# A change to a kernel

A Trainium2 kernel in Tile for eight cores. Each change is traced through the code before it is run; then its result is given, and at the end why.

## The inputs

From the reference program:

~~~python
kernel_name = 'mk_sandwich_d1_jaxref_r8_81556a'
~~~

The reference program's inputs, by name, type and shape, before any split over the cores:

~~~text
L0_attn_hidden_states: bfloat16 [8, 256, 512]
L0_attn_w_in: bfloat16 [1284, 512]
L0_attn_conv_w: bfloat16 [768, 4]
L0_attn_conv_b: bfloat16 [768]
L0_attn_A_log: bfloat16 [4]
L0_attn_D: bfloat16 [4]
L0_attn_dt_bias: bfloat16 [4]
L0_attn_w_out: bfloat16 [512, 512]
L0_attn_ln1_w: bfloat16 [512]
L0_attn_ln2_w: bfloat16 [512]
L0_attn_gate_w: bfloat16 [1792, 512]
L0_attn_up_w: bfloat16 [1792, 512]
L0_attn_down_w: bfloat16 [512, 1792]
L0_ffn_W_up: bfloat16 [512, 512]
L0_ffn_gate_w: bfloat16 [4, 512]
L0_ffn_expert_bias: bfloat16 [4]
L0_ffn_lora_A: bfloat16 [4, 8, 512]
L0_ffn_lora_B: bfloat16 [4, 512, 8]
~~~

## The kernel

This version passes the check below.

~~~python
import math
from contextlib import ExitStack
from concourse import mybir
from concourse.kernels.custom_comms.operand import get_peer_info
from concourse.libnrt import PhysicalAddress
from concourse.replica_groups import logical_to_physical_core_id
F32 = mybir.dt.float32
BF = mybir.dt.bfloat16
H16 = mybir.dt.float16
AF = mybir.ActivationFunctionType
OP = mybir.AluOpType
ET = mybir.EngineType
GROUPS = [list(range(8))]
EPS = 1e-5
DT_SCALE = 2.0 ** -8
Y_SCALE = 2.0 ** -7
O_SCALE = 2.0 ** -15
A_FLOOR = -30000.0
EPS_O = EPS * O_SCALE * O_SCALE
def input_shard_spec():
    a = ("core_a", "core_b", "hbm")
    return {
        "L0_attn_hidden_states": (a, None, None),
        "L0_attn_w_out": (a, None),
        "L0_attn_gate_w": (a, None),
        "L0_attn_up_w": (a, None),
        "L0_attn_down_w": (a, None),
        "L0_ffn_W_up": (a, None),
    }
def kernel(tc, ins, outs):
    nc = tc.nc
    V, S, T, G = nc.vector, nc.scalar, nc.tensor, nc.gpsimd
    A = lambda n: ins["L0_attn_" + n]
    F = lambda n: ins["L0_ffn_" + n]
    out = outs[0]
    fl = lambda t: t.rearrange("p h q -> p (h q)")
    def bcast(ap, n):
        return ap.unsqueeze(2).broadcast_to([ap.shape[0], ap.shape[1], n])
    def mid(ap, n):
        return ap.unsqueeze(1).broadcast_to([ap.shape[0], n, ap.shape[1]])
    with (
        tc.sbuf_pool(name="const", bufs=1) as cp,
        tc.sbuf_pool(name="work", bufs=2) as wp,
        tc.psum_pool(name="tp", bufs=2) as tpp,
        tc.psum_pool(name="mm", bufs=4) as mmp,
        tc.psum_pool(name="po", bufs=1) as pop,
        tc.manual_schedule(engines={ET.PE, ET.DVE, ET.Activation, ET.Pool, ET.SP}),
        ExitStack() as es,
    ):
        def ctile(shape, dt, name):
            return cp.tile(shape, dt, name=name, tag=name)
        def wtile(shape, dt, name):
            return wp.tile(shape, dt, name=name, tag=name)
        def mm():
            return mmp.tile([128, 512], F32, name="mm", tag="mm")
        def ob_psum(c):
            return pop.tile([128, 512], F32, name=f"po{c}", tag=f"po{c}")
        def mmb():
            return mmp.tile([128, 1024], BF, name="mm", tag="mm")
        def tp(dt):
            return tpp.tile([128, 512 if dt == F32 else 1024], dt, name="tp", tag="tp")
        x = ctile([128, 2, 512], BF, "x")
        wT = ctile([128, 4, 768], BF, "wT")
        zT = ctile([128, 4, 512], BF, "zT")
        mg = [ctile([128, 4, 224], BF, f"mg{m}") for m in range(2)]
        won = ctile([128, 512], BF, "won")
        dn = ctile([128, 896], BF, "dn")
        sm = ctile([40, 512], BF, "sm")
        lnv = ctile([8, 128], BF, "lnv")
        cwn = ctile([6, 128, 4], BF, "cwn")
        cbn = ctile([6, 128], BF, "cbn")
        vec4 = ctile([128, 4, 4], BF, "vec4")
        lbn = ctile([128, 4, 32], BF, "lbn")
        win = A("w_in")
        xin = A("hidden_states")[0, :, :]
        dsh = A("down_w")[:, :].rearrange("o (t c) -> t o c", t=2)
        L = nc.sync.dma_start
        for c in range(2):
            L(out=x[:, c, :], in_=xin[c * 128:(c + 1) * 128, :])
        S.dma_start(out=sm[0:4, :], in_=win[1280:1284, :])
        S.dma_start(out=vec4[:, 1, :], in_=A("A_log")[:].partition_broadcast(128))
        nc.sync.dma_start_transpose(out=wT[:], in_=win[512:1280, :])
        nc.sync.dma_start_transpose(out=zT[:], in_=win[0:512, :])
        nc.sync.dma_start_transpose(out=mg[0][:], in_=A("gate_w")[:, :])
        nc.sync.dma_start_transpose(out=mg[1][:], in_=A("up_w")[:, :])
        L(out=dn[0:64], in_=dsh[0])
        L(out=dn[64:128], in_=dsh[1])
        L(out=vec4[:, 2, :], in_=A("D")[:].partition_broadcast(128))
        idb = ctile([128, 128], BF, "idb")
        idh = ctile([128, 128], H16, "idh")
        m1 = ctile([128, 128], BF, "m1")
        ones = ctile([128, 256], BF, "ones")
        half = ctile([128, 1], F32, "half")
        mhalf = ctile([128, 2], F32, "mhalf")
        epsx = ctile([128, 2], F32, "epsx")
        epso = ctile([128, 1], F32, "epso")
        e4 = ctile([128, 4], F32, "e4")
        two4 = ctile([128, 4], F32, "two4")
        xp = ctile([128, 6, 259], H16, "xp")
        warm = ctile([128, 1], F32, "warm")
        def diag(t, val):
            G.memset(t[:], 0.0)
            G.affine_select(out=t[:], in_=t[:], compare_op=OP.not_equal, fill=val, base=0, pattern=[[-1, 128]], channel_multiplier=1)
        V.memset(ones[:], 1.0)
        V.memset(warm[:], 1.0)
        V.memset(mhalf[:], -0.5)
        V.memset(half[:], 0.5)
        V.memset(two4[:], 2.0)
        V.memset(epsx[:, 0:1], EPS * O_SCALE ** -2)
        V.memset(epsx[:, 1:2], EPS * EPS)
        V.memset(epso[:], EPS_O)
        V.memset(e4[:], math.e)
        V.memset(xp[:, :, 0:3], 0.0)
        G.dma_start(out=lnv[0:4, :], in_=A("ln1_w")[:].rearrange("(a p) -> a p", p=128))
        G.dma_start(out=cwn[:], in_=A("conv_w")[:, :].rearrange("(a p) k -> a p k", p=128))
        G.dma_start(out=vec4[:, 0, :], in_=A("dt_bias")[:].partition_broadcast(128))
        diag(idb, 1.0)
        diag(idh, 1.0)
        G.dma_start(out=won[0:64, :], in_=A("w_out")[:, :])
        G.dma_start(out=won[64:128, :], in_=F("W_up")[:, :])
        G.dma_start(out=cbn[:], in_=A("conv_b")[:].rearrange("(a p) -> a p", p=128))
        G.dma_start(out=lnv[4:8, :], in_=A("ln2_w")[:].rearrange("(a p) -> a p", p=128))
        S.activation(warm[:], warm[:], AF.Sqrt)
        pos = [ob_psum(0), ob_psum(1)]
        def warmup(n):
            for i in range(n):
                T.matmul(pos[i % 2][:, i // 2 % 2 * 256:i // 2 % 2 * 256 + 256], lhsT=ones[:, 0:128], rhs=ones[:, 0:256], start=i < 4, stop=True, skip_group_check=True)
        def rstd(dst, src):
            G.tensor_tensor(out=dst, in0=src, in1=mhalf[:, 0:src.shape[1]], op=OP.pow)
        warmup(14)
        woT = ctile([128, 8, 4, 64], BF, "woT")
        wuT = ctile([128, 8, 4, 64], BF, "wuT")
        guT = [ctile([128, 4, 8, 224], BF, f"guT{m}") for m in range(2)]
        dT = [ctile([128, 8, 7, 64], BF, f"dT{t}") for t in range(2)]
        allo = [ctile([128, 8, 512], BF, f"allo{c}") for c in range(2)]
        def send(n, o, i, pat):
            inc = cc.remote_dma_broadcast_einops(o[:], i[:], remote_sem=cc.sems[n], repeat=pat)
            return lambda: cc.wait_inc(cc.sems[n], inc, acquire=[o[:]])
        xm = ctile([128, 2, 512], H16, "xm")
        h1n = ctile([128, 2, 512], H16, "h1n")
        hT = ctile([128, 4, 256], H16, "hT")
        lnT = ctile([128, 8], F32, "lnT")
        cwT = ctile([128, 6, 4], F32, "cwT")
        cbT = ctile([128, 6], F32, "cbT")
        sT = ctile([128, 4, 40], BF, "sT")
        av = ctile([128, 4], F32, "av")
        al4 = ctile([128, 4], F32, "al4")
        mvx = [ctile([128, 2], F32, f"mvx{c}") for c in range(2)]
        vex = [ctile([128, 1], F32, f"vex{c}") for c in range(2)]
        sdx = [ctile([128, 2], F32, f"sdx{c}") for c in range(2)]
        nmx = [ctile([128, 1], F32, f"nmx{c}") for c in range(2)]
        rsx = [ctile([128, 2], F32, f"rsx{c}") for c in range(2)]
        st = [wtile([128, 6], F32, "bst") for c in range(2)]
        def sqrt_x(c, n):
            S.activation(sdx[c][:, n:n + 1], mvx[c][:, 1:2], AF.Sqrt, bias=epsx[:, n:n + 1], scale=1.0 + EPS if n else O_SCALE ** -2)
        V.bn_stats(out=st[0][:], in_=x[:, 0, :])
        V.bn_aggr(out=mvx[0][:], in_=st[0][:])
        sqrt_x(0, 1)
        V.bn_stats(out=st[1][:], in_=x[:, 1, :])
        V.reciprocal(out=rsx[0][:, 1:2], in_=sdx[0][:, 1:2])
        V.bn_aggr(out=mvx[1][:], in_=st[1][:])
        sqrt_x(1, 1)
        sqrt_x(0, 0)
        sqrt_x(1, 0)
        S.activation(warm[:], warm[:], AF.Softplus)
        G.tensor_copy(al4[:], vec4[:, 1, :])
        G.tensor_tensor(out=av[:], in0=e4[:], in1=al4[:], op=OP.pow)
        p = mmb()
        T.transpose(p[:, 0:4], lnv[0:4, :], idb[0:4, 0:4])
        for k in range(4):
            T.transpose(p[:, 16 + k * 6:16 + (k + 1) * 6], cwn[:, :, k], idb[0:6, 0:6])
        p2 = mmb()
        for k in range(4):
            T.transpose(p2[:, k * 4:(k + 1) * 4], sm[0:4, k * 128:(k + 1) * 128], idb[0:4, 0:4])
        warmup(3)
        def h1n_e(c):
            V.tensor_scalar(out=h1n[:, c, :], in0=x[:, c, :], scalar1=mvx[c][:, 0:1], scalar2=rsx[c][:, 1:2], op0=OP.subtract, op1=OP.mult)
        h1n_e(0)
        V.tensor_copy(lnT[:, 0:4], p[:, 0:4])
        V.reciprocal(out=rsx[1][:, 1:2], in_=sdx[1][:, 1:2])
        V.tensor_copy(cwT[:].rearrange("p b k -> p k b"), p[:, 16:40].rearrange("p (k b) -> p k b", k=4))
        h1n_e(1)
        V.tensor_copy(sT[:, :, 0:4], p2[:, 0:16].rearrange("p (k f) -> p k f", k=4))
        cdg = ctile([128, 4, 4, 128], BF, "cdg")
        def conv_diag(b0):
            G.affine_select(
                out=cdg[:, b0:b0 + 2].rearrange("p b k m -> p (b k) m"),
                in_=bcast(cwT[:, b0:b0 + 2].rearrange("p b k -> p (b k)"), 128),
                compare_op=OP.is_equal, fill=0.0, base=0, pattern=[[0, 8], [-1, 128]], channel_multiplier=1)
        conv_diag(0)
        G.memset(m1[:], 1.0)
        G.affine_select(out=m1[:], in_=m1[:], compare_op=OP.is_gt, fill=0.0, base=0, pattern=[[-1, 128]], channel_multiplier=1)
        for c in range(2):
            ph = tp(H16)
            for k in range(4):
                T.transpose(ph[:, k * 128:(k + 1) * 128], h1n[:, c, k * 128:(k + 1) * 128], idh[:])
            V.tensor_tensor(
                out=hT[:, :, c * 128:(c + 1) * 128],
                in0=ph[:, 0:512].rearrange("p (k t) -> p k t", k=4),
                in1=bcast(lnT[:, 0:4], 128), op=OP.mult)
        warmup(6)
        pd = mm()
        for c in range(2):
            for k in range(4):
                T.matmul(pd[:, c * 4:c * 4 + 4], lhsT=hT[:, k, c * 128:(c + 1) * 128], rhs=sT[:, k, 0:4], start=k == 0, stop=k == 3)
        u = ctile([128, 8], F32, "u")
        dt = ctile([128, 8], F32, "dt")
        a = ctile([128, 8], F32, "a")
        ahb = ctile([128, 8], H16, "ahb")
        dts = ctile([128, 8], F32, "dts")
        by2 = lambda t: t.rearrange("p (c h) -> p c h", c=2)
        V.tensor_tensor(out=by2(u[:]), in0=by2(pd[:, 0:8]), in1=mid(vec4[:, 0, :], 2), op=OP.add)
        S.activation(dt[:], u[:], AF.Softplus)
        S.activation(warm[:], warm[:], AF.Exp)
        V.scalar_tensor_tensor(out=by2(a[:]), in0=by2(dt[:]), scalar=-1.0, in1=mid(av[:], 2), op0=OP.mult, op1=OP.mult)
        V.tensor_scalar(out=ahb[:], in0=a[:], scalar1=A_FLOOR, scalar2=None, op0=OP.max)
        V.tensor_scalar(out=dts[:], in0=dt[:], scalar1=DT_SCALE, scalar2=None, op0=OP.mult)
        for c in range(2):
            V.reciprocal(out=rsx[c][:, 0:1], in_=sdx[c][:, 0:1])
            V.scalar_tensor_tensor(out=nmx[c][:], in0=mvx[c][:, 0:1], scalar=-1.0, in1=rsx[c][:, 0:1], op0=OP.mult, op1=OP.mult)
        rhi = ctile([128, 8, 128], H16, "rhi")
        for c in range(2):
            h4 = slice(c * 4, c * 4 + 4)
            G.affine_select(out=rhi[:, h4], in_=bcast(ahb[:, h4], 128), compare_op=OP.is_ge, fill=0.0, base=0, pattern=[[0, 4], [1, 128]], channel_multiplier=-1)
        def wi(b, k):
            return zT[:, k, b * 128:(b + 1) * 128] if b < 4 else wT[:, k, (b - 4) * 128:(b - 3) * 128]
        def inproj(b0):
            pz = mm()
            for j in range(2):
                for k in range(4):
                    T.matmul(pz[:, j * 256:(j + 1) * 256], lhsT=wi(b0 + j, k), rhs=hT[:, k, :], start=k == 0, stop=k == 3)
            return pz
        def xp_e(pz, b0, eng):
            eng(xp[:, b0:b0 + 2, 3:259], pz[:].rearrange("p (j t) -> p j t", j=2))
        mwo = ctile([128, 4, 64], BF, "mwo")
        mwu = ctile([128, 4, 64], BF, "mwu")
        md = [ctile([128, 7, 64], BF, f"md{t}") for t in range(2)]
        pz8 = inproj(8)
        pz4 = inproj(4)
        conv_diag(2)
        G.dma_start(out=lbn[:], in_=F("lora_B")[:, :, :].rearrange("e (p a) r -> p e (a r)", p=128))
        G.dma_start(out=sm[4:8, :], in_=F("gate_w")[:, :])
        G.dma_start(out=sm[8:40, :], in_=F("lora_A")[:, :, :].rearrange("e r h -> (e r) h"))
        G.dma_start(out=vec4[:, 3, :], in_=F("expert_bias")[:].partition_broadcast(128))
        cc = es.enter_context(tc.collective(
            replica_groups=GROUPS, shared_outs=[woT[:], wuT[:], guT[0][:], guT[1][:], dT[0][:], dT[1][:], allo[0][:], allo[1][:]], sems=11))
        edt = ctile([128, 2, 4, 128], F32, "edt")
        ebc = ctile([128, 4, 128], F32, "ebc")
        wdec = ctile([128, 4], F32, "wdec")
        cva = ctile([128, 2, 256], F32, "cva")
        def cva_e(k):
            for j in range(2):
                b = 4 + j
                if k == 0:
                    V.tensor_scalar(out=cva[:, j], in0=xp[:, b, 0:256], scalar1=cwT[:, b, 0:1], scalar2=None, op0=OP.mult)
                    continue
                V.scalar_tensor_tensor(out=cva[:, j], in0=xp[:, b, k:k + 256], scalar=cwT[:, b, k:k + 1], in1=cva[:, j], op0=OP.mult, op1=OP.add)
        def decay(c):
            pD = mm()
            T.matmul(pD[:], lhsT=m1[:], rhs=fl(rhi[:, c * 4:c * 4 + 4]), start=True, stop=True)
            S.activation(fl(edt[:, c]), pD[:], AF.Exp)
        def mask(c):
            G.affine_select(out=edt[:, c], in_=edt[:, c], compare_op=OP.is_ge, fill=0.0, base=0, pattern=[[0, 4], [1, 128]], channel_multiplier=-1)
        xp_e(pz8, 4, V.tensor_copy)
        xp_e(pz4, 0, V.tensor_copy)
        cva_e(0)
        decay(0)
        pz6 = inproj(6)
        xp_e(pz6, 2, V.tensor_copy)
        cva_e(1)
        decay(1)
        pC = mm()
        T.matmul(pC[:], lhsT=ones[:, 0:128], rhs=fl(rhi[:, 4:8]), start=True, stop=True)
        S.activation(fl(ebc[:]), pC[:], AF.Exp)
        pw = mm()
        T.matmul(pw[:, 0:4], lhsT=m1[:], rhs=ahb[:, 0:4], start=True, stop=True)
        S.activation(wdec[:], pw[:, 0:4], AF.Exp)
        S.activation(warm[:], warm[:], AF.Silu)
        pwo = tp(BF)
        for k in range(4):
            T.transpose(pwo[:, k * 128:(k + 1) * 128], won[:, k * 128:(k + 1) * 128], idb[:])
        T.transpose(pwo[:, 512:520], lnv[:], idb[0:8, 0:8])
        T.transpose(pwo[:, 520:526], cbn[:], idb[0:6, 0:6])
        pv = pwo[:, 0:512].rearrange("p (k m c) -> p k m c", k=4, m=2)
        V.tensor_copy(mwo[:], pv[:, :, 0, :])
        V.tensor_copy(cbT[:], pwo[:, 520:526])
        waits = [send(0, woT, mwo, "R p k c -> S p R k c")]
        for m in range(2):
            waits.append(send(1 + m, guT[m], mg[m], "R p k c -> S p k R c"))
        mask(0)
        mask(1)
        cva_e(2)
        cva_e(3)
        V.tensor_tensor(out=edt[:, 0], in0=edt[:, 0], in1=bcast(dts[:, 0:4], 128), op=OP.mult)
        V.tensor_tensor(out=wdec[:], in0=wdec[:], in1=dts[:, 0:4], op=OP.mult)
        V.tensor_copy(mwu[:], pv[:, :, 1, :])
        V.tensor_copy(lnT[:, 4:8], pwo[:, 516:520])
        ddg = ctile([128, 4, 128], BF, "ddg")
        dsc = ctile([128, 4], F32, "dsc")
        V.tensor_scalar(out=dsc[:], in0=vec4[:, 2, :], scalar1=DT_SCALE, scalar2=None, op0=OP.mult)
        G.affine_select(out=ddg[:], in_=bcast(dsc[:], 128), compare_op=OP.is_equal, fill=0.0, base=0, pattern=[[0, 4], [-1, 128]], channel_multiplier=1)
        G.tensor_tensor(out=edt[:, 1], in0=edt[:, 1], in1=bcast(dts[:, 4:8], 128), op=OP.mult)
        lbc = ctile([128, 4, 4, 8], BF, "lbc")
        G.tensor_copy(lbc[:], lbn[:].rearrange("p e (a r) -> p a e r", a=4))
        xc = ctile([128, 6, 256], H16, "xc")
        def conv(b0):
            pz = mm()
            for j in range(2):
                b = b0 + j
                for k in range(4):
                    T.matmul(pz[:, j * 256:(j + 1) * 256], lhsT=cdg[:, b, k, :], rhs=xp[:, b, k:k + 256], start=k == 0, stop=k == 3)
            for j in range(2):
                S.activation(xc[:, b0 + j, :], pz[:, j * 256:(j + 1) * 256], AF.Silu, bias=cbT[:, b0 + j:b0 + j + 1])
        tk = ctile([128, 3, 128], H16, "tk")
        sz = ctile([128, 4, 256], H16, "sz")
        y16 = ctile([128, 4, 256], H16, "y16")
        xs = ctile([128, 4, 128], H16, "xs")
        sts = ctile([128, 4, 128], H16, "sts")
        ce = ctile([128, 4, 128], H16, "ce")
        att = [ctile([128, 512], H16, f"att{c}") for c in range(2)]
        csl = [slice(c * 128, (c + 1) * 128) for c in range(2)]
        def att_mm(c):
            pa = mm()
            T.matmul(pa[:], lhsT=xc[:, 1, csl[c]], rhs=xc[:, 2:6, csl[c]], start=True, stop=True)
            return pa
        def att_e(c, pa, q=None):
            qs = slice(0, 512) if q is None else slice(q * 256, q * 256 + 256)
            V.tensor_tensor(out=att[c][:, qs], in0=pa[:, qs], in1=fl(edt[:, c])[:, qs], op=OP.mult)
        def z_mm(b0):
            pz = inproj(b0)
            S.activation(sz[:, b0:b0 + 2, :], pz[:].rearrange("p (j t) -> p j t", j=2), AF.Silu)
        def y_out(c, py, h0, n):
            V.scalar_tensor_tensor(out=y16[:, h0:h0 + n, csl[c]], in0=py[:, 0:n * 128].rearrange("p (h q) -> p h q", h=n), scalar=Y_SCALE, in1=sz[:, h0:h0 + n, csl[c]], op0=OP.mult, op1=OP.mult)
        def outproj_h0(c):
            po = pos[c]
            S.activation(po[:], x[:, c, :], AF.Identity, bias=nmx[c][:], scale=rsx[c][:, 0:1])
            return po
        def outproj(c, po, hs):
            for h in hs:
                T.matmul(po[:], lhsT=y16[:, h, csl[c]], rhs=woT[:, :, h, :], start=False, stop=h == 3, skip_group_check=True)
        lbT = ctile([32, 512], BF, "lbT")
        def small_weights_t():
            p, pb = tp(BF), tp(BF)
            for k in range(4):
                T.transpose(p[:, k * 40:(k + 1) * 40], sm[:, k * 128:(k + 1) * 128], idb[0:40, 0:40])
            for q in range(4):
                T.transpose(pb[0:32, q * 128:(q + 1) * 128], lbc[:, q].rearrange("p e r -> p (e r)"), idb[:])
            return p, pb
        def small_weights_e(p, pb):
            S.copy(sT[:, :, 4:40], p[:, 0:160].rearrange("p (k f) -> p k f", k=4)[:, :, 4:40])
            S.copy(lbT[:].rearrange("e (p a) -> e a p", a=4), pb[0:32, 0:512].rearrange("e (a p) -> e a p", a=4))
        conv(0)
        conv(2)
        for j in range(2):
            S.activation(xc[:, 4 + j, :], cva[:, j], AF.Silu, bias=cbT[:, 4 + j:5 + j])
        z_mm(0)
        ptk = tp(H16)
        T.transpose(ptk[:, 0:128], xc[:, 0, 0:128], idh[:])
        T.transpose(ptk[:, 128:256], xc[:, 0, 128:256], idh[:])
        T.transpose(ptk[:, 256:384], xc[:, 1, 0:128], idh[:])
        V.tensor_copy(tk[:], ptk[:, 0:384].rearrange("p (j t) -> p j t", j=3))
        for h in range(4):
            V.tensor_scalar(out=xs[:, h, :], in0=tk[:, 0, :], scalar1=wdec[:, h:h + 1], scalar2=None, op0=OP.mult)
        z_mm(2)
        pa0 = att_mm(0)
        att_e(0, pa0, 0)
        att_e(0, pa0, 1)
        ps = mm()
        T.matmul(ps[:], lhsT=tk[:, 2, :], rhs=fl(xs[:]), start=True, stop=True)
        pa1 = att_mm(1)
        S.copy(fl(sts[:]), ps[:])
        po0, po1 = outproj_h0(0), outproj_h0(1)
        for q in range(2):
            qs = slice(q * 256, q * 256 + 256)
            py0 = mm()
            T.matmul(py0[:, 0:256], lhsT=tk[:, 0, :], rhs=fl(ddg[:])[:, qs], start=True, stop=False)
            T.matmul(py0[:, 0:256], lhsT=tk[:, 0, :], rhs=att[0][:, qs], start=False, stop=True)
            y_out(0, py0, 2 * q, 2)
        att_e(1, pa1)
        V.tensor_tensor(out=ce[:], in0=xc[:, 2:6, 128:256], in1=ebc[:], op=OP.mult)
        small_t = small_weights_t()
        waits[0]()
        outproj(0, po0, range(4))
        small_weights_e(*small_t)
        py1 = mm()
        T.matmul(py1[:], lhsT=tk[:, 1, :], rhs=fl(ddg[:]), start=True, stop=False)
        T.matmul(py1[:], lhsT=tk[:, 1, :], rhs=att[1][:], start=False, stop=False)
        for h in range(4):
            T.matmul(py1[:, h * 128:(h + 1) * 128], lhsT=sts[:, h, :], rhs=ce[:, h, :], start=False, stop=h == 3)
        def rms_sq(c, po):
            sq = wtile([128, 512], F32, "sq")
            ss = wtile([128, 1], F32, "ss")
            S.activation(sq[:], po[:], AF.Square, scale=512.0 ** -0.5, accum_out=ss[:])
            r2 = wtile([128, 1], F32, "r2")
            ms = wtile([128, 1], F32, "ms")
            V.tensor_scalar(out=ms[:], in0=ss[:], scalar1=EPS_O, scalar2=None, op0=OP.add)
            rstd(r2[:], ms[:])
            return r2
        def rms_h2(po, r2):
            h2 = [wtile([128, 256], H16, f"h2{q}") for q in range(2)]
            for q in range(2):
                S.activation(h2[q][:], po[:, q * 256:(q + 1) * 256], AF.Copy, scale=r2[:])
            return h2
        def h2t(c, h2):
            ts = []
            for q in range(2):
                p = tp(H16)
                for k in range(2):
                    T.transpose(p[:, k * 128:(k + 1) * 128], h2[q][:, k * 128:(k + 1) * 128], idh[:])
                t = ctile([128, 2, 128], H16, f"h2T{c}{q}")
                V.tensor_tensor(out=t[:], in0=p[:, 0:256].rearrange("p (k t) -> p k t", k=2), in1=bcast(lnT[:, 4 + 2 * q:6 + 2 * q], 128), op=OP.mult)
                ts += [t[:, 0, :], t[:, 1, :]]
            return ts
        pdn = tp(BF)
        for j in range(7):
            T.transpose(pdn[:, j * 128:(j + 1) * 128], dn[:, j * 128:(j + 1) * 128], idb[:])
        r2_0 = rms_sq(0, po0)
        h2_0 = rms_h2(po0, r2_0)
        y_out(1, py1, 0, 4)
        pv = pdn[:, 0:896].rearrange("p (j t c) -> p j t c", j=7, t=2)
        V.tensor_copy(md[0][:], pv[:, :, 0, :])
        V.tensor_copy(md[1][:], pv[:, :, 1, :])
        outproj(1, po1, range(2))
        h2T = [h2t(0, h2_0), None]
        outproj(1, po1, range(2, 4))
        waits.append(send(3, dT[0], md[0], "R p j c -> S p R j c"))
        waits.append(send(4, dT[1], md[1], "R p j c -> S p R j c"))
        waits.append(send(5, wuT, mwu, "R p k c -> S p R k c"))
        for w in waits[1:]:
            w()
        def gu_mm(c, b0, n, m):
            gf = guT[m][:].rearrange("p k r c -> p k (r c)")
            pp = mm()
            for j in range(n):
                b = b0 + j
                for k in range(4):
                    T.matmul(pp[:, j * 128:(j + 1) * 128], lhsT=gf[:, k, b * 128:(b + 1) * 128], rhs=h2T[c][k], start=k == 0, stop=k == 3)
            return pp
        def gate_e(pg, n):
            sg = wp.tile([128, 512], BF, name="sg", tag="sg", bufs=4)
            S.activation(sg[:, 0:n * 128], pg[:, 0:n * 128], AF.Silu)
            return sg
        def act_e(sg, pu, n):
            act = wp.tile([128, 4, 128], BF, name="act", tag="act", bufs=5)
            V.scalar_tensor_tensor(out=act[:, 0:n, :].rearrange("p j t -> p (j t)"), in0=sg[:, 0:n * 128], scalar=O_SCALE, in1=pu[:, 0:n * 128], op0=OP.mult, op1=OP.mult)
            return act
        def dn_mm(c, act, b0, n, last):
            for j in range(n):
                t, b = divmod(b0 + j, 7)
                T.matmul(pos[c][:], lhsT=act[:, j, :], rhs=dT[t][:, :, b, :], start=False, stop=last and j == n - 1, skip_group_check=True)
        obs = [ctile([128, 512], BF, f"ob{c}") for c in range(2)]
        def inv_sd(var, eps, quick):
            r = wtile([128, 1], F32, "r1")
            sd = wtile([128, 1], F32, "ve1")
            if quick:
                S.activation(sd[:], var, AF.Sqrt, bias=eps)
            else:
                V.tensor_tensor(out=sd[:], in0=var, in1=eps, op=OP.add)
                rstd(r[:], sd[:])
            return r, sd
        class Last:
            def __init__(self, c, quick):
                self.c, self.quick, self.po = c, quick, pos[c]
            def stats(self):
                st = wtile([128, 6], F32, "bst")
                self.mv = wtile([128, 2], F32, "bmv")
                V.bn_stats(out=st[:], in_=self.po[:])
                V.bn_aggr(out=self.mv[:], in_=st[:])
                self.r, self.sd = inv_sd(self.mv[:, 1:2], epso[:], self.quick)
            def cov(self):
                junk = wtile([128, 512], F32, "junk")
                self.cv = wtile([128, 1], F32, "cov")
                V.scalar_tensor_tensor(out=junk[:], in0=self.po[:], scalar=2.0 / 512, in1=xm[:, self.c, :], op0=OP.mult, op1=OP.mult, accum_out=self.cv[:])
            def norm(self):
                if self.quick:
                    V.reciprocal(out=self.r[:], in_=self.sd[:])
                self.dd = [wtile([128, 256], H16, f"dd{q}") for q in range(2)]
                for q in range(2):
                    V.tensor_scalar(out=self.dd[q][:], in0=self.po[:, q * 256:(q + 1) * 256], scalar1=self.mv[:, 0:1], scalar2=self.r[:], op0=OP.subtract, op1=OP.mult)
            def var0(self):
                t1 = wtile([128, 1], F32, "t1")
                S.activation(t1[:], self.mv[:, 1:2], AF.Copy, scale=self.r[:])
                self.c0 = wtile([128, 1], F32, "c0")
                S.activation(self.c0[:], t1[:], AF.Identity, bias=vex[self.c][:], scale=self.r[:])
            def var(self):
                self.sd = wtile([128, 1], F32, "sd")
                if self.quick:
                    S.activation(self.sd[:], self.cv[:], AF.Sqrt, bias=self.c0[:], scale=self.r[:])
                else:
                    v1 = wtile([128, 1], F32, "v1")
                    V.scalar_tensor_tensor(out=v1[:], in0=self.cv[:], scalar=self.r[:], in1=self.c0[:], op0=OP.mult, op1=OP.add)
                    G.tensor_tensor(out=self.sd[:], in0=v1[:], in1=half[:], op=OP.pow)
            def x1(self):
                self.xn = wtile([128, 512], H16, "x1")
                for q in range(2):
                    qs = slice(q * 256, (q + 1) * 256)
                    G.tensor_tensor(out=self.xn[:, qs], in0=self.dd[q][:], in1=x[:, self.c, qs], op=OP.add)
            def logits(self):
                self.lg = wtile([128, 4], F32, "lg")
                V.scalar_tensor_tensor(out=self.lg[:], in0=vec4[:, 3, :], scalar=self.sd[:], in1=self.plt[:, 0:4], op0=OP.mult, op1=OP.add)
            def eps3(self):
                self.e3 = wtile([128, 1], F32, "e3")
                V.tensor_scalar(out=self.e3[:], in0=self.sd[:], scalar1=self.sd[:], scalar2=EPS, op0=OP.mult, op1=OP.mult)
            def pxo(self, k):
                return self.pxt[k // 2][:, (k % 2) * 128:(k % 2) * 128 + 128]
            def x1m(self):
                self.xmn = [wtile([128, 256], H16, f"xmn{q}") for q in range(2)]
                for q in range(2):
                    G.tensor_tensor(out=self.xmn[q][:], in0=self.dd[q][:], in1=xm[:, self.c, q * 256:(q + 1) * 256], op=OP.add)
            def pt(self):
                self.pxt = [tp(H16), tp(H16)]
                for k in range(4):
                    T.transpose(self.pxo(k), self.xmn[k // 2][:, (k % 2) * 128:(k % 2) * 128 + 128], idh[:])
            def px0(self):
                self.pxt = [tp(F32), tp(F32)]
                for k in range(4):
                    T.matmul(self.pxo(k), lhsT=xm[:, self.c, k * 128:(k + 1) * 128], rhs=idh[:], start=k % 2 == 0, stop=False, skip_group_check=True)
            def px(self):
                for k in range(4):
                    T.matmul(self.pxo(k), lhsT=self.dd[k // 2][:, (k % 2) * 128:(k % 2) * 128 + 128], rhs=idh[:], start=False, stop=True, skip_group_check=True)
            def xT(self):
                t = [wtile([128, 2, 128], H16, f"xT{i}") for i in range(2)]
                for q in range(2):
                    S.copy(fl(t[q][:]), self.pxt[q][:, 0:256])
                self.xt = [t[k // 2][:, k % 2, :] for k in range(4)]
            def pl(self):
                self.plt = tp(F32)
                for k in range(4):
                    T.matmul(self.plt[:, 0:36], lhsT=self.xt[k], rhs=sT[:, k, 4:40], start=k == 0, stop=k == 3)
            def pf(self, q):
                if q == 0:
                    self.pft = [ob_psum(self.c), None]
                else:
                    self.pft[1] = mm()
                for k in range(4):
                    T.matmul(self.pft[q][:, 0:256], lhsT=self.xt[k], rhs=wuT[:, 4 * q:4 * q + 4, k, :], start=k == 0, stop=False)
            def pick(self):
                pl = self.plt
                mx = wtile([128, 1], F32, "mx")
                V.reduce_max(out=mx[:], in_=self.lg[:], axis=mybir.AxisListType.X)
                eq = wtile([128, 4], F32, "eq")
                V.tensor_scalar(out=eq[:], in0=self.lg[:], scalar1=mx[:, 0:1], scalar2=None, op0=OP.is_equal)
                cum = wtile([128, 4], F32, "cum")
                V.tensor_tensor_scan(out=cum[:], data0=two4[:], data1=eq[:], initial=0.0, op0=OP.mult, op1=OP.add)
                self.zm = wtile([128, 32], H16, "zm")
                V.scalar_tensor_tensor(out=self.zm[:].rearrange("p (e r) -> p e r", e=4), in0=bcast(cum[:], 8), scalar=1.0, in1=pl[:, 4:36].rearrange("p (e r) -> p e r", e=4), op0=OP.is_equal, op1=OP.mult)
            def zT(self):
                p = tp(H16)
                T.transpose(p[0:32, 0:128], self.zm[:], idh[:])
                self.zt = wtile([32, 128], H16, "zT")
                V.tensor_copy(self.zt[:], p[0:32, 0:128])
            def lora(self):
                for q in range(2):
                    T.matmul(self.pft[q][:, 0:256], lhsT=self.zt[:], rhs=lbT[:, q * 256:(q + 1) * 256], start=False, stop=True)
            def ln(self):
                st = wtile([128, 2, 6], F32, "bst2")
                self.mv = wtile([128, 2], F32, "bmv")
                for q in range(2):
                    V.bn_stats(out=st[:, q, :], in_=self.pft[q][:, 0:256])
                V.bn_aggr(out=self.mv[:], in_=st[:])
                self.r, self.sd = inv_sd(self.mv[:, 1:2], self.e3[:], self.quick)
                if self.quick:
                    V.reciprocal(out=self.r[:], in_=self.sd[:])
            def bias(self):
                self.nbr = wtile([128, 1], F32, "nbr")
                V.scalar_tensor_tensor(out=self.nbr[:], in0=self.mv[:, 0:1], scalar=-1.0, in1=self.r[:], op0=OP.mult, op1=OP.mult)
            def scale(self):
                self.nf = nf = [wtile([128, 256], H16, f"nf{q}") for q in range(2)]
                S.activation(nf[0][:], self.pft[0][:, 0:256], AF.Identity, bias=self.nbr[:], scale=self.r[:])
                V.tensor_scalar(out=nf[1][:], in0=self.pft[1][:, 0:256], scalar1=self.mv[:, 0:1], scalar2=self.r[:], op0=OP.subtract, op1=OP.mult)
            def out(self, q):
                qs = slice(q * 256, (q + 1) * 256)
                V.tensor_tensor(out=obs[self.c][:, qs], in0=self.nf[q][:], in1=self.xn[:, qs], op=OP.add)
        sp = [(0, 4), (4, 4), (8, 3), (11, 3)]
        acts = []
        def g0(i):
            return gate_e(gu_mm(0, *sp[i], 0), sp[i][1])
        def u0(i, sg):
            acts.append(act_e(sg, gu_mm(0, *sp[i], 1), sp[i][1]))
        sgs = [g0(0), g0(1)]
        h2_1 = rms_h2(po1, rms_sq(1, po1))
        sgs += [g0(2), g0(3)]
        u0(0, sgs[0])
        u0(1, sgs[1])
        h2T[1] = h2t(1, h2_1)
        u0(2, sgs[2])
        for c in range(2):
            V.tensor_scalar(out=xm[:, c, :], in0=x[:, c, :], scalar1=mvx[c][:, 0:1], scalar2=None, op0=OP.subtract)
            V.tensor_scalar(out=vex[c][:], in0=mvx[c][:, 1:2], scalar1=EPS, scalar2=None, op0=OP.add)
        u0(3, sgs[3])
        for i in range(4):
            dn_mm(0, acts[i], *sp[i], i == 3)
        sp1 = [(0, 4), (4, 3), (7, 3), (10, 2), (12, 2)]
        A0, A1 = Last(0, False), Last(1, True)
        acts = [None] * 5
        def g(i):
            b0, n = sp1[i]
            return gate_e(gu_mm(1, b0, n, 0), n)
        def u(i, sg):
            b0, n = sp1[i]
            return sg, gu_mm(1, b0, n, 1), n
        def d(i):
            b0, n = sp1[i]
            dn_mm(1, acts[i], b0, n, i == 4)
        A0.stats()
        s0 = g(0)
        u0 = u(0, s0)
        A0.norm()
        A0.x1m()
        acts[0] = act_e(*u0)
        A0.cov()
        A0.var0()
        s1 = g(1)
        u1 = u(1, s1)
        A0.pt()
        A0.xT()
        A0.var()
        A0.x1()
        acts[1] = act_e(*u1)
        d(0)
        s2 = g(2)
        A0.pl()
        A0.logits()
        A0.eps3()
        A0.pf(0)
        A0.pick()
        u2 = u(2, s2)
        A0.zT()
        acts[2] = act_e(*u2)
        A0.pf(1)
        d(1)
        s3 = g(3)
        A0.lora()
        u3 = u(3, s3)
        A0.ln()
        acts[3] = act_e(*u3)
        s4 = g(4)
        u4 = u(4, s4)
        A0.bias()
        acts[4] = act_e(*u4)
        A0.scale()
        d(2)
        d(3)
        d(4)
        S.activation(warm[:], warm[:], AF.Sqrt)
        def fsend(c, pieces):
            for arm in tc.SwitchCoreId([ET.Pool, ET.SP]):
                rank = arm.logical % 8
                place = [PhysicalAddress.from_phys(logical_to_physical_core_id(arm.logical - rank + r, arm.node_id_4), node_id=arm.node_id_4) for r in range(8)]
                for slot, ps, qs in pieces:
                    rows = slice(c * 128 + ps.start, c * 128 + ps.stop)
                    if rank:
                        peer = get_peer_info(arm.pa, place[0])
                        cc.remote_dma(
                            allo[c][ps, rank, qs], obs[c][ps, qs], remote_sem=cc.sems[slot],
                            pid=peer.peer_pid, routing_id=peer.peer_routing_id, dma_engine_mask=peer.peer_dma_mask)
                    else:
                        inc = sum(get_peer_info(place[r], place[0]).peer_dma_mask.bit_count() for r in range(1, 8))
                        cc.wait_inc(cc.sems[slot], inc, acquire=[allo[c][ps, 1:8, qs]])
                        nc.sync.dma_start(out=out[1:8, rows, qs].rearrange("r p d -> p r d"), in_=allo[c][ps, 1:8, qs])
        A1.stats()
        A0.out(1)
        A0.out(0)
        nc.sync.dma_start(out=out[0, 0:128, :], in_=obs[0][:])
        fsend(0, [(6, slice(0, 128), slice(0, 512))])
        A1.norm()
        A1.cov()
        A1.var0()
        dm = mm()
        for i in range(14):
            T.matmul(dm[:, 0:256], lhsT=ones[:, 0:128], rhs=ones[:, 0:256], start=True, stop=True)
        A1.px0()
        A1.px()
        A1.xT()
        A1.var()
        A1.x1()
        for i in range(4):
            T.matmul(dm[:, 0:256], lhsT=ones[:, 0:128], rhs=ones[:, 0:256], start=True, stop=True)
        A1.pl()
        A1.logits()
        A1.pf(0)
        A1.pf(1)
        A1.pick()
        A1.zT()
        A1.eps3()
        A1.lora()
        A1.ln()
        A1.bias()
        A1.scale()
        A1.out(1)
        A1.out(0)
        nc.sync.dma_start(out=out[0, 128:256, :], in_=obs[1][:])
        fsend(1, [(7 + i, slice(64 * (i % 2), 64 * (i % 2) + 64), slice(256 - 256 * (i // 2), 512 - 256 * (i // 2))) for i in range(4)])
~~~

## The check

Each version is built for the chip and then run in the instruction-level simulator with its race detector on. The run must end, and the outputs must be finite and agree with the reference within bounds. A version can fail by a data race, a semaphore race, a deadlock, NaN or inf, wrong values, a read of memory that it has not written, or a refusal by the build. The simulator fills memory that was never written with NaN and refuses most reads of bytes that still belong to an earlier tile. Tile gives a tile its slot at its first write; tiles of one tag take their slots in the order in which the code first writes them, while other ready work may be reordered; a deadlock over slots is found when the kernel is built.

## Change 1, to the kernel above

~~~diff
--- before.py
+++ after.py
@@ -115,19 +115,20 @@
         G.dma_start(out=cwn[:], in_=A("conv_w")[:, :].rearrange("(a p) k -> a p k", p=128))
         G.dma_start(out=vec4[:, 0, :], in_=A("dt_bias")[:].partition_broadcast(128))
         diag(idb, 1.0)
-        diag(idh, 1.0)
         G.dma_start(out=won[0:64, :], in_=A("w_out")[:, :])
         G.dma_start(out=won[64:128, :], in_=F("W_up")[:, :])
         G.dma_start(out=cbn[:], in_=A("conv_b")[:].rearrange("(a p) -> a p", p=128))
         G.dma_start(out=lnv[4:8, :], in_=A("ln2_w")[:].rearrange("(a p) -> a p", p=128))
         S.activation(warm[:], warm[:], AF.Sqrt)
         pos = [ob_psum(0), ob_psum(1)]
+        warmed = []
         def warmup(n):
-            for i in range(n):
-                T.matmul(pos[i % 2][:, i // 2 % 2 * 256:i // 2 % 2 * 256 + 256], lhsT=ones[:, 0:128], rhs=ones[:, 0:256], start=i < 4, stop=True, skip_group_check=True)
+            for i in range(len(warmed), len(warmed) + n):
+                warmed.append(i)
+                T.matmul(pos[i % 2][:, i // 2 % 2 * 256:i // 2 % 2 * 256 + 256], lhsT=ones[:, 0:128], rhs=ones[:, 0:256], start=i < 2, stop=True, skip_group_check=True)
         def rstd(dst, src):
             G.tensor_tensor(out=dst, in0=src, in1=mhalf[:, 0:src.shape[1]], op=OP.pow)
-        warmup(14)
+        warmup(15)
         woT = ctile([128, 8, 4, 64], BF, "woT")
         wuT = ctile([128, 8, 4, 64], BF, "wuT")
         guT = [ctile([128, 4, 8, 224], BF, f"guT{m}") for m in range(2)]
@@ -154,6 +155,7 @@
         def sqrt_x(c, n):
             S.activation(sdx[c][:, n:n + 1], mvx[c][:, 1:2], AF.Sqrt, bias=epsx[:, n:n + 1], scale=1.0 + EPS if n else O_SCALE ** -2)
         V.bn_stats(out=st[0][:], in_=x[:, 0, :])
+        V.tensor_copy(idh[:], idb[:])
         V.bn_aggr(out=mvx[0][:], in_=st[0][:])
         sqrt_x(0, 1)
         V.bn_stats(out=st[1][:], in_=x[:, 1, :])
@@ -172,15 +174,14 @@
         p2 = mmb()
         for k in range(4):
             T.transpose(p2[:, k * 4:(k + 1) * 4], sm[0:4, k * 128:(k + 1) * 128], idb[0:4, 0:4])
-        warmup(3)
+        warmup(1)
         def h1n_e(c):
             V.tensor_scalar(out=h1n[:, c, :], in0=x[:, c, :], scalar1=mvx[c][:, 0:1], scalar2=rsx[c][:, 1:2], op0=OP.subtract, op1=OP.mult)
         h1n_e(0)
         V.tensor_copy(lnT[:, 0:4], p[:, 0:4])
         V.reciprocal(out=rsx[1][:, 1:2], in_=sdx[1][:, 1:2])
-        V.tensor_copy(cwT[:].rearrange("p b k -> p k b"), p[:, 16:40].rearrange("p (k b) -> p k b", k=4))
+        V.tensor_copy(sT[:, :, 0:4], p2[:, 0:16].rearrange("p (k f) -> p k f", k=4))
         h1n_e(1)
-        V.tensor_copy(sT[:, :, 0:4], p2[:, 0:16].rearrange("p (k f) -> p k f", k=4))
         cdg = ctile([128, 4, 4, 128], BF, "cdg")
         def conv_diag(b0):
             G.affine_select(
@@ -198,6 +199,8 @@
                 out=hT[:, :, c * 128:(c + 1) * 128],
                 in0=ph[:, 0:512].rearrange("p (k t) -> p k t", k=4),
                 in1=bcast(lnT[:, 0:4], 128), op=OP.mult)
+            if c == 0:
+                V.tensor_copy(cwT[:].rearrange("p b k -> p k b"), p[:, 16:40].rearrange("p (k b) -> p k b", k=4))
         warmup(6)
         pd = mm()
         for c in range(2):
@@ -265,9 +268,6 @@
         xp_e(pz4, 0, V.tensor_copy)
         cva_e(0)
         decay(0)
-        pz6 = inproj(6)
-        xp_e(pz6, 2, V.tensor_copy)
-        cva_e(1)
         decay(1)
         pC = mm()
         T.matmul(pC[:], lhsT=ones[:, 0:128], rhs=fl(rhi[:, 4:8]), start=True, stop=True)
@@ -275,6 +275,9 @@
         pw = mm()
         T.matmul(pw[:, 0:4], lhsT=m1[:], rhs=ahb[:, 0:4], start=True, stop=True)
         S.activation(wdec[:], pw[:, 0:4], AF.Exp)
+        pz6 = inproj(6)
+        xp_e(pz6, 2, V.tensor_copy)
+        cva_e(1)
         S.activation(warm[:], warm[:], AF.Silu)
         pwo = tp(BF)
         for k in range(4):
@@ -340,7 +343,7 @@
                 T.matmul(po[:], lhsT=y16[:, h, csl[c]], rhs=woT[:, :, h, :], start=False, stop=h == 3, skip_group_check=True)
         lbT = ctile([32, 512], BF, "lbT")
         def small_weights_t():
-            p, pb = tp(BF), tp(BF)
+            p, pb = mmb(), mmb()
             for k in range(4):
                 T.transpose(p[:, k * 40:(k + 1) * 40], sm[:, k * 128:(k + 1) * 128], idb[0:40, 0:40])
             for q in range(4):
@@ -361,10 +364,10 @@
         V.tensor_copy(tk[:], ptk[:, 0:384].rearrange("p (j t) -> p j t", j=3))
         for h in range(4):
             V.tensor_scalar(out=xs[:, h, :], in0=tk[:, 0, :], scalar1=wdec[:, h:h + 1], scalar2=None, op0=OP.mult)
-        z_mm(2)
         pa0 = att_mm(0)
         att_e(0, pa0, 0)
         att_e(0, pa0, 1)
+        z_mm(2)
         ps = mm()
         T.matmul(ps[:], lhsT=tk[:, 2, :], rhs=fl(xs[:]), start=True, stop=True)
         pa1 = att_mm(1)
@@ -378,10 +381,8 @@
             y_out(0, py0, 2 * q, 2)
         att_e(1, pa1)
         V.tensor_tensor(out=ce[:], in0=xc[:, 2:6, 128:256], in1=ebc[:], op=OP.mult)
-        small_t = small_weights_t()
         waits[0]()
         outproj(0, po0, range(4))
-        small_weights_e(*small_t)
         py1 = mm()
         T.matmul(py1[:], lhsT=tk[:, 1, :], rhs=fl(ddg[:]), start=True, stop=False)
         T.matmul(py1[:], lhsT=tk[:, 1, :], rhs=att[1][:], start=False, stop=False)
@@ -420,6 +421,8 @@
         pv = pdn[:, 0:896].rearrange("p (j t c) -> p j t c", j=7, t=2)
         V.tensor_copy(md[0][:], pv[:, :, 0, :])
         V.tensor_copy(md[1][:], pv[:, :, 1, :])
+        small_t = small_weights_t()
+        small_weights_e(*small_t)
         outproj(1, po1, range(2))
         h2T = [h2t(0, h2_0), None]
         outproj(1, po1, range(2, 4))
~~~

### Trace

1. The hunks in order.
 - `diag(idh, 1.0)` is removed from Pool. `idh` is instead written by `V.tensor_copy(idh[:], idb[:])`, placed after the first `bn_stats`.
 - `warmup` keeps a running count in `warmed`. `start` becomes `i < 2`, and the calls become 15, 1 and 6. It touches PSUM tags po0 and po1.
 - The `cwT` copy out of `p` leaves its place between `h1n_e(0)` and `h1n_e(1)`, and the `sT` copy takes that place. The `cwT` copy goes into the `for c in range(2)` transpose loop, under `if c == 0`.
 - `pz6 = inproj(6)`, its evacuation and `cva_e(1)` move after the `wdec` exponential (tag mm).
 - `small_weights_t` draws from `mmb()` instead of `tp(BF)`.
 - `z_mm(2)` moves after the two `att_e(0, ...)` calls.
 - `small_weights_t` and `small_weights_e` move after the `md` copies.

2. `idh`: is it written before its first reader, and is the copy legal? Both tiles are `[128, 128]` in SBUF, BF to H16, and 0 and 1 are exact in both. `idb` is written by Pool in `diag(idb, 1.0)`, earlier in the code, and that work needs nothing from the Vector engine. The first reader of `idh` is `T.transpose(ph[...], h1n[...], idh[:])`, well after the copy. This closes on the position of the copy line.

3. `warmup`: are all written-bits set when `outproj` accumulates on po0 and po1 with `start=False`?
 - Trip i=0: bank po0, columns 0:256, start.
 - Trip i=1: po1, 0:256, start.
 - Trip i=2: i // 2 % 2 = 1, so po0, 256:512, no start. The clear at i=0 covered the whole 2 KiB bank, so this trip overwrites and sets the bits.
 - Trip i=3: the same for po1.
 - Trips 4 to 14 add onto set bits.
 - The second call runs only i=15: po1, 256:512. The third runs 16 to 21, with no start.

 The Trainium skill's PSUM page says that a matmul with the first flag clears a whole bank over its quadrants, that other matmuls set bits, and that ScalarE writes leave the bits alone. So all 512 columns are set in both banks after i=3 and stay set. `S.activation(po[:], x[:, c, :], ...)` then replaces the data, and `outproj` adds to it. The range is formed before the appends, so its bounds do not drift. The warm-up is sound.

4. `sT` earlier: `p2` is filled by four transposes before the copy, and its readers come at `pd`. Nothing is disturbed.

5. `cwT` later: who reads it, and where does the first read stand relative to the moved write? The readers are `conv_diag(0)`, `cva_e` and `conv_diag(2)`. The code after `h1n_e(1)` runs:
 - `cdg = ctile(...)` and `def conv_diag(b0)`;
 - `conv_diag(0)`;
 - `G.memset(m1[:], 1.0)` and its select;
 - `for c in range(2):`, holding the transposes, the `hT` product and, new, `if c == 0: V.tensor_copy(cwT[:]..., p[:, 16:40]...)`.

 Did the diff also move the call `conv_diag(0)`? The hunk at -172,15 +174,14 ends inside `conv_diag` with an offset of +1. The next hunk begins at -198 +199, again +1. No line between them changed, so the call stays ahead of the loop.

6. Consequence of step 5. `conv_diag(0)` issues `G.affine_select(..., in_=bcast(cwT[:, 0:2]..., 128), ...)` while no instruction before it has written `cwT`. `cwT` comes from `ctile`, so it has its own tag in a pool of one buffer, and the only line that writes it is the moved copy. Could tracked dependencies rescue it? Dependencies follow the traced accesses: a read traced ahead of the write makes the later copy wait for the read, not the reverse. So on every schedule Pool reads columns 0:2 of `cwT`, 8 floats per partition, before they hold anything. The diagonal positions of `cdg[:, 0:2]` would take those bytes and pass them through `conv(0)` into `xc[:, 0:2]`. The access itself is already a read of unwritten memory.

7. The other `cwT` readers: `conv_diag(2)` comes after `pz4 = inproj(4)`, and `cva_e(0)` later still. Both follow the copy and are sound. The source `p` keeps its mm slot: the order is p, p2, pd, pz8, pz4, and the copy out of `p` precedes the first write of `pz4` in the code.

8. `pz6` later: mm continues pD, pD, pC, pw, pz6. The first pD is drained by the `edt` exponential issued before. The writes `xp[:, 2:4]` precede `conv(2)`, their reader. `cva_e(1)` stays ahead of `cva_e(2)`. This closes.

9. `z_mm(2)` later: mm gives conv, conv, z, pa0, z, ps, pa1, py0, py0, py1. `sz[:, 2:4]` is first read by `y_out(0, py0, 2 * q, 2)` at q=1, after `z_mm(2)`. The tile of `conv(0)` is drained by its Silu. This closes.

10. Small weights: `p` and `pb` take mm slots that earlier tiles have freed: ps is read by `S.copy(fl(sts[:]), ps[:])`, pa1 by `att_e(1, pa1)` and the py0 tiles by `y_out`. These reads come earlier in the code. `mmb` is `[128, 1024]` BF, one 2 KiB bank, and transposes write the input dtype. tp now runs ph 0, ph 1, pwo 0, ptk 1, pdn 0, and every earlier tenant is read before reuse. `sT[:, :, 4:40]` and `lbT` are read only in `pl` and `lora`, much later. On PE the new transposes wait on loads, on `idb` and `lbc`, and on drained slots, all of which stand earlier in the code, so no cycle forms.

11. Weighing. The warm-up bits, the `idh` copy, the slot reuse and the late small weights all hold. One fault stands, and it is certain: `conv_diag(0)` reads `cwT` ahead of its only write. It is met early, before any output. NaN would follow downstream, but the unwritten read comes first. The forecast is a failure as a read of memory never written.

Verdict before the run: it reads memory that it has not written, or goes out of bounds (chance of passing: 3 in 100).

### Result

The version read memory that it had not written, or went out of bounds.

~~~text
concourse.bass_interp.WorkerFailure: Worker process crashed during simulation: 1 (exit code 1), 2 (exit code 1), 3 (exit code 1), 4 (exit code 1), 5 (exit code 1), 6 (exit code 1), 7 (exit code 1), 8 (exit code 1)
Worker 1 raised RuntimeError: Attempt to read data for sbuf tensor cwT_198 (id: 43) accessed memory that's uninitialized
(The other workers' errors are in this exception's `raised`, and on stderr.)
~~~

## Trying a fix

Steps 5 and 6 found this fault. The `cwT` of `cwT_198` is the tile that `conv_diag(0)` reads on Pool; the moved copy is its only writer. The call must follow that copy; placing it after the transpose loop keeps the copy where the change put it.

~~~diff
--- before.py
+++ after.py
@@ -189,5 +189,4 @@
                 in_=bcast(cwT[:, b0:b0 + 2].rearrange("p b k -> p (b k)"), 128),
                 compare_op=OP.is_equal, fill=0.0, base=0, pattern=[[0, 8], [-1, 128]], channel_multiplier=1)
-        conv_diag(0)
         G.memset(m1[:], 1.0)
         G.affine_select(out=m1[:], in_=m1[:], compare_op=OP.is_gt, fill=0.0, base=0, pattern=[[-1, 128]], channel_multiplier=1)
@@ -202,4 +201,5 @@
             if c == 0:
                 V.tensor_copy(cwT[:].rearrange("p b k -> p k b"), p[:, 16:40].rearrange("p (k b) -> p k b", k=4))
+        conv_diag(0)
         warmup(6)
         pd = mm()
~~~

Pool now builds `cdg[:, 0:2]` after the traced write of `cwT`, and still long before `conv(0)` reads it. Pool builds `m1` first, which needs nothing from the moved call. The copy waits only for transposes of `p`, so no cycle arises. The crash came early and could have hidden a later fault in the small weights, but recounting tags mm and tp shows every earlier tenant drained. A pass is likely. Chance of passing: 92 in 100.

The patched version passed the check.

The run confirms that the order of copy and call was the fault and shows no second one; the patched version was not run on a chip. It cures and keeps every move of change 1; it takes away the place of the `cdg[:, 0:2]` select ahead of the loop's copy, which was the fault itself, and its place ahead of the `m1` memset and select, which need nothing from it. Directly under that copy would serve too. "The copy waits only for transposes of `p`" is too narrow: in Vector's queue it also follows the first `hT` product, which needs `ph` and `lnT`.

## Why change 1 failed

A read traced ahead of a tile's only write makes the write wait for it, never the reverse. The rule comes from the order of the accesses in the code. Before the change, the copy between `h1n_e(0)` and `h1n_e(1)` stood ahead of the call and protected it. A chip would be harmed (not run): `cdg[:, 0:2]` would hold stale bytes as convolution weights, and `conv(0)` carries them into `xc[:, 0:2]`.

The trace in hindsight. The trace found the real cause. Step 5 decided it, by working out from the hunk offsets (+1 on both sides) that the unchanged call still stood ahead of the loop; step 6 added the single writer and the direction of the dependency. Both hold. Step 3 agrees with a recount of the warm-up trips, and steps 8, 9 and 10 with one of the order in which the mm and tp tiles are first written. The patched version keeps the `idh` copy, the warm-up count, the later `z_mm(2)` and the late small weights, so its pass settles those points together for the simulator, though none was tested alone.

To carry over. When a write to a tile moves later, list every reader that needs what it writes, including calls on unchanged lines between hunks, and check that each is still traced after the write: a read traced first makes the write wait for it, not the other way round.
